# A change to a kernel

A Trainium2 kernel in Tile. Each change is traced through the code before it is run; then its result is given, and at the end why.

## The inputs

From the reference program:

~~~python
kernel_name = 'mk_adj_resnorm_d2_adj_64_948a06'
~~~

The reference program's inputs, by name, type and shape:

~~~text
x: float32 [128, 128, 64]
adj: float32 [128, 128, 128]
L0_gnn_W1: float32 [128, 192]
L0_gnn_b1: float32 [192]
L0_gnn_W2: float32 [192, 64]
L0_gnn_b2: float32 [64]
L1_gnn_W1: float32 [64, 64]
L1_gnn_b1: float32 [64]
L1_gnn_W2: float32 [64, 64]
L1_gnn_b2: float32 [64]
L1_gnn_W_ih: float32 [192, 64]
L1_gnn_b_ih: float32 [192]
L1_gnn_W_hh: float32 [192, 64]
L1_gnn_b_hh: float32 [192]
~~~

## The kernel

This version passes the check below.

~~~python
from contextlib import ExitStack
import concourse.bass as bass
import concourse.tile as tile
from concourse import mybir
from concourse.masks import make_identity, make_upper_triangular
from concourse._compat import with_exitstack
F32 = mybir.dt.float32
BF16 = mybir.dt.bfloat16
I32 = mybir.dt.int32
AF = mybir.ActivationFunctionType
ALU = mybir.AluOpType
AX = mybir.AxisListType
N = 128
F = 64
H = 192
HC = 96
G = 4
K = 64
W0 = 8
W1 = 4
C = 2
CH = 2
BIGR = 2.0 ** 23
EPS = 1e-5
PER = 100000
TIMETABLE = {
    "load": (-268618,), "masks": (-266066,), "ranks": (-232900, -232900), "degrees": (-257102, -254423),
    "turned": (-224742, -220574), "counts": (-234901,), "offsets": (-217678, -211964, -197704, -192380, -189932),
    "owners": (-35894, -35894), "places": (-179586, -177714),
    "pieces": (-221915, -212465, -212465, -212025, -212025, -210034, -207896, -206287, -204509, -201502, -201502),
    "others": (-93885, -63613), "values0": (-168677, -168312, -168312), "pick0": (-187243, -177588, -157318, -147219),
    "pick1": (-101562, -99096), "over0": (-86465, -86465), "over2": (-91716, -89070), "base0": (-71690,),
    "base1": (-115079,), "base2": (-74898,), "base3": (-66289,), "together0": (-90368, -86071, -54801),
    "sums0": (-16639, -16639, -6895), "joined0": (-42043,), "joined2": (-9054,),
    "together1": (-31159, -22707, -22707), "together2": (-54332, -29252, -26680), "sums2": (-10324, -7550, -6743),
    "together3": (-14410, -11697, -11388), "second": (1322, 1729, 6614, 12070, 12714, 14947), "turn": (17589, 19125),
    "message1": (22148, 22871), "message2": (24221, 25357), "message3": (34134, 47496),
    "gates": (52002, 52335, 59212, 59212, 60471, 61641),
    "update": (63484, 134926, 134926, 146356, 147450, 212137, 231447, 236648, 276814),
    "seed0": (-137838, -111380, -107532, -90909, -89996, -88760, -70167, -48540),
    "gather0": (-132826, -123102, -109699, -102053, -101463, -95122, -90696, -82750, -82750, -77811, -77618, -69952,
        -66122, -48012, -38905, -32104), "keep0": (-129922, -97944, -81962, -65602),
    "reduce": (-116740, -102949, -100299, -89511, -89215, -81357, -75312, -71801, -69013, -44762, -33692, -24596),
    "seed1": (-80653, -43141), "gather1": (-77673, -72671, -67801, -55447, -41338, -33923, -28108, -20295),
    "keep1": (-76545, -38998), "reduce1": (-70927, -59829, -52180, -31003, -23063, -16037),
}
SETUP = (-227883, -212853, -185033, -155144, -101231, 22249)
FIRST = {
    "load": (-236749, -176840), "masks": (-192323,), "ranks": (-160512, -153527), "degrees": (-172354, -159518),
    "turned": (-108605, -102394), "counts": (-146837,), "offsets": (-115482, -109556, -106790, -103472, -99536),
    "places": (-98687, -93949),
    "pieces": (-169807, -166786, -164278, -164278, -164278, -164278, -158634, -152826, -143767, -142875, -113691),
    "values0": (-148521, -139633, -130220), "pick0": (-141784, -133982, -133982, -103074), "pick1": (-92485, -74065),
    "over0": (-88306, -87641),
}
@with_exitstack
def adj_resnorm_kernel(
    ctx: ExitStack,
    tc: tile.TileContext,
    x: bass.AP,
    xT: bass.AP,
    adjT: bass.AP,
    w1: bass.AP,
    b1: bass.AP,
    w2: bass.AP,
    b2: bass.AP,
    g_w1: bass.AP,
    g_b1: bass.AP,
    g_w2: bass.AP,
    g_b2: bass.AP,
    w_ihT: bass.AP,
    b_ih: bass.AP,
    w_hhT: bass.AP,
    b_hh: bass.AP,
    out: bass.AP,
):
    nc = tc.nc
    NB = x.shape[1]
    ng = NB // G
    const = ctx.enter_context(tc.tile_pool(name="const", bufs=1))
    ident = const.tile([N, N], F32, name="ident")
    ident_h = const.tile([N, N], BF16, name="ident_h")
    minus = const.tile([N, N], BF16, name="minus")
    upper = const.tile([N, N], F32, name="upper")
    incl = const.tile([N, N], BF16, name="incl")
    incl2 = const.tile([N, N], BF16, name="incl2")
    strict = const.tile([N, N], BF16, name="strict")
    strict_w = const.tile([N, N], BF16, name="strict_w")
    halves = const.tile([N, 2], BF16, name="halves")
    ones_h = const.tile([N, N], BF16, name="ones_h")
    zeros = const.tile([N, 512], BF16, name="zeros")
    nhalf = const.tile([N, G], F32, name="nhalf")
    nseg_all = const.tile([N, NB], BF16, name="nseg_all")
    iota = const.tile([N, N], BF16, name="iota")
    step = const.tile([N, N], BF16, name="step")
    ramp = const.tile([N, W0 + W1, N], BF16, name="ramp")
    wab = const.tile([N, 2, H], F32, name="wab")
    wall = const.tile([N, 2 * H], F32, name="wall")
    w2c = const.tile([N, 2, F], F32, name="w2c")
    b1c = const.tile([N, 2], F32, name="b1c")
    b2bc = const.tile([N, F], F32, name="b2bc")
    NBI = H + 256 + F
    bias = const.tile([N, NBI], F32, name="bias")
    three = const.tile([N, NBI], BF16, name="three")
    bi = const.tile([N, H], F32, name="bi")
    b1r, bias3, gb2 = three[:, 0:H], three[:, H : H + 256], three[:, H + 256 : NBI]
    gw1 = const.tile([N, N], F32, name="gw1")
    gw2 = const.tile([N, N], F32, name="gw2")
    gb1 = const.tile([N, 1], F32, name="gb1")
    wm = const.tile([N, H], F32, name="wm")
    wx = const.tile([N, H], F32, name="wx")
    def each(t, n):
        return t.rearrange("p (o c) -> p o c", o=1).to_broadcast([t.shape[0], n, t.shape[1]])
    def three_rows(cs, piece, at):
        for c in range(3):
            nc.vector.tensor_copy(piece[:, cs], bias[:, cs])
            if c == 0:
                nc.vector.tensor_scalar(three[:, cs], piece[:, cs], at[:, c : c + 1], None, ALU.mult)
            else:
                nc.vector.scalar_tensor_tensor(
                    out=three[:, cs], in0=piece[:, cs], scalar=at[:, c : c + 1], in1=three[:, cs],
                    op0=ALU.mult, op1=ALU.add,
                )
            if c < 2:
                nc.vector.tensor_sub(bias[:, cs], bias[:, cs], piece[:, cs])
    def setup(ps_g, ps_w):
        def spread(t, src):
            nc.sync.dma_start(t, src.rearrange("(o n) -> o n", o=1).to_broadcast(list(t.shape)))
        for h in range(2):
            nc.sync.dma_start(wab[h * F : (h + 1) * F], w1.rearrange("(c f) h -> f c h", c=2))
        yield
        nc.vector.memset(bias, 0.0)
        nc.sync.dma_start(w2c[:, 0, :], w2[0:N])
        for h in range(2):
            nc.sync.dma_start(w2c[h * F : (h + 1) * F, 1, :], w2[N:H])
        spread(bias[0:3, 0:H], b1)
        spread(bias[F : F + 3, 0 : H - N], b1[N:H])
        spread(bias[F : F + 3, H - N : H], b1[0:N])
        nc.sync.dma_start(b1c[:, 0:1], b1[0:N].rearrange("(h o) -> h o", o=1))
        nc.sync.dma_start(b1c[0:F, 1:2], b1[N:H].rearrange("(h o) -> h o", o=1))
        make_identity(nc, ident)
        make_upper_triangular(nc, upper)
        nc.gpsimd.memset(nhalf, -0.5)
        for i in range(W0 + W1):
            nc.gpsimd.memset(ramp[:, i, :], 2.0 * i + 1.0)
        nc.vector.memset(ones_h, 1.0)
        nc.vector.memset(zeros, 0.0)
        nc.vector.memset(halves, 0.0)
        for h in range(2):
            nc.vector.memset(halves[h * K : (h + 1) * K, h : h + 1], 1.0)
        nc.vector.tensor_copy(ident_h, ident)
        nc.vector.tensor_scalar_mul(minus, ident, -1.0)
        nc.vector.tensor_sub(strict, upper, ident)
        nc.vector.scalar_tensor_tensor(out=incl2, in0=strict, scalar=2.0, in1=ident_h, op0=ALU.mult, op1=ALU.add)
        nc.vector.memset(incl2[0:K, K:N], 0.0)
        nc.vector.tensor_scalar_mul(strict_w, strict, -2.0 * W1)
        nc.vector.tensor_copy(incl, upper)
        nc.vector.tensor_copy(step, ident)
        nc.vector.tensor_sub(step[:, 1:N], ident[:, 1:N], ident[:, 0 : N - 1])
        at = const.tile([N, 3], F32, name="at")
        nc.vector.tensor_add(at, ident[:, 0:3], ident[:, F : F + 3])
        nc.vector.memset(gw1, 0.0)
        nc.vector.memset(gw2, 0.0)
        for i in range(3):
            p = ps_g.tile([N, 2, 512], F32, tag="g", name="pv")
            for c in range(2):
                nc.tensor.matmul(p[:, c, :], ones_h, zeros, start=True, stop=True)
        ips = ps_w.tile([N, N], F32, tag="w", name="ips")
        nc.tensor.matmul(ips, ones_h, strict, start=True, stop=True)
        yield
        nc.vector.tensor_add(wall[0:F, 0:H], wab[0:F, 0, :], wab[0:F, 1, :])
        nc.vector.tensor_scalar_mul(wall[0:F, H : 2 * H], wab[0:F, 1, :], -1.0)
        for o, c in ((0, slice(N, H)), (H - N, slice(0, N))):
            k = c.stop - c.start
            nc.vector.tensor_add(wall[F:N, o : o + k], wab[F:N, 0, c], wab[F:N, 1, c])
            nc.vector.tensor_scalar_mul(wall[F:N, H + o : H + o + k], wab[F:N, 1, c], -1.0)
        nc.vector.tensor_copy(iota, ips)
        yield
        piece = const.tile([N, NBI], BF16, name="piece")
        three_rows(slice(0, H), piece, at)
        yield
        for t, src in ((gw1, g_w1), (gw2, g_w2)):
            for h in range(2):
                nc.sync.dma_start(t[h * F : (h + 1) * F, h * F : (h + 1) * F], src)
        spread(bi, b_ih)
        spread(bias[:, H + F : H + 256], b_hh)
        spread(bias[:, H + 256 : NBI], g_b2)
        spread(b2bc, b2)
        for h in range(2):
            hs = slice(h * F, (h + 1) * F)
            nc.sync.dma_start(gb1[hs], g_b1.rearrange("(h o) -> h o", o=1))
            nc.sync.dma_start(wm[hs, 0:F], w_ihT[:, 128:H])
            nc.sync.dma_start(wm[hs, F:H], w_ihT[:, 0:128])
            nc.sync.dma_start(wx[hs, :], w_hhT)
        yield
        nc.vector.tensor_copy(bias[:, H : H + F], bi[:, 128:H])
        nc.vector.tensor_add(bias[:, H + F : 2 * H], bias[:, H + F : 2 * H], bi[:, 0:128])
        nc.vector.tensor_scalar_mul(bias[:, H + 256 : NBI], bias[:, H + 256 : NBI], 0.5)
        three_rows(slice(H, NBI), piece, at)
    def wide(t, n, w=F):
        return t.rearrange("p (g o) -> p g o", o=1).to_broadcast([N, n, w])
    def made(s, key, pool, shape, dtype, **how):
        if key not in s:
            s[key] = pool.tile(shape, dtype, **how)
        return s[key]
    def tail_parts(s, work, ps_w, n, store):
        name = s["name"]
        side = nc.vector if name == str(ng - 1) else nc.gpsimd
        def layernorm(y, tag, into):
            stats = work.tile([N, n, 6], F32, tag="st" + tag, name=f"stats{tag}_{name}")
            mv = work.tile([N, n, 2], F32, tag="mv" + tag, name=f"mv{tag}_{name}")
            for i in range(n):
                nc.vector.bn_stats(stats[:, i, :], y[:, i, :])
            for i in range(n):
                nc.vector.bn_aggr(mv[:, i, :], stats[:, i, :])
            yield
            ve = work.tile([N, n], F32, tag="ve" + tag, name=f"ve{tag}_{name}")
            nc.gpsimd.tensor_scalar(ve, mv[:, :, 1], EPS, None, ALU.add)
            nm = work.tile([N, n], F32, tag="nm" + tag, name=f"nm{tag}_{name}")
            nc.gpsimd.tensor_scalar(nm, mv[:, :, 0], -1.0, None, ALU.mult)
            rs = work.tile([N, n], F32, tag="rs" + tag, name=f"rs{tag}_{name}")
            nc.gpsimd.tensor_tensor(rs, ve, nhalf[:, 0:n], ALU.pow)
            yield
            nc.gpsimd.tensor_tensor(nm, nm, rs, ALU.mult)
            yield
            s[into] = work.tile([N, n, F], F32, tag=into, name=f"{into}_{name}")
            for i in range(n):
                nc.scalar.activation(
                    s[into][:, i, :], y[:, i, :], AF.Identity, bias=nm[:, i : i + 1], scale=rs[:, i : i + 1]
                )
        def filler(n):
            if name == str(ng - 1):
                p = s["spare"]
                for i in range(n):
                    nc.tensor.matmul(p, ones_h, zeros, start=True, stop=True)
        def second():
            ps = [ps_w.tile([N, 2, F], F32, tag="w", name=f"pw{name}") for h in range(2)]
            hm = s["hmT"]
            for i in range(n):
                nc.tensor.matmul(ps[i % 2][:, i // 2, :], hm[:, i // 2, i % 2, :], w2c[:, 0, :], start=i < 2, stop=False)
            yield
            for i in range(n):
                hs = slice(i % 2 * F, (i % 2 + 1) * F)
                nc.tensor.matmul(ps[i % 2][:, i // 2, :], hm[hs, i // 2, 2, :], w2c[hs, 1, :], start=False, stop=i >= 2)
            yield
            y = work.tile([N, n, F], F32, tag="y0", name=f"y0_{name}")
            for h in range(2):
                nc.vector.tensor_add(y[:, h:n:2, :], ps[h], s["t4"][:, h:n:2, :])
            filler(9)
            yield from layernorm(y, "0", "x1")
        def turn():
            p = ps_w.tile([N, 2, N], F32, tag="w", name=f"pt{name}")
            for i in range(2):
                nc.tensor.transpose(p[:, i, :], s["x1"][:, 2 * i : 2 * i + 2, :], ident)
            yield
            filler(2)
            s["x1T"] = work.tile([N, 2, N], F32, tag="x1T", name=f"x1T{name}")
            nc.scalar.copy(s["x1T"], p)
        def message1():
            p = ps_w.tile([N, 2, N], F32, tag="w", name=f"pm{name}")
            nc.tensor.matmul(p, gw1, s["x1T"], start=True, stop=True)
            yield
            filler(2)
            s["m1"] = work.tile([N, 2, N], F32, tag="m1", name=f"m1_{name}")
            nc.scalar.activation(s["m1"], p, AF.Relu, bias=gb1)
        def message2():
            p = ps_w.tile([N, n, F], F32, tag="w", name=f"pn{name}")
            nc.tensor.matmul(p, ones_h, each(gb2, n), start=True, stop=False)
            for i in range(2):
                nc.tensor.matmul(p[:, 2 * i : 2 * i + 2, :], s["m1"][:, i, :], gw2, start=False, stop=i == 1)
            yield
            filler(1)
            s["m2"] = work.tile([N, n, F], F32, tag="m2", name=f"m2_{name}")
            nc.scalar.activation(s["m2"], p, AF.Relu)
        def message3():
            p = ps_w.tile([N, 2, N], F32, tag="w", name=f"pa{name}")
            for i in range(2):
                for h in range(2):
                    nc.tensor.matmul(
                        p[h * F : (h + 1) * F, i, :], s["m2"][:, 2 * i + h, :], s["adjT"][:, 2 * i + h, :],
                        start=True, stop=True,
                    )
            yield
            filler(1)
            s["mT"] = work.tile([N, 2, N], F32, tag="mT", name=f"mT{name}")
            nc.scalar.activation(s["mT"], p, AF.Relu)
        def gates():
            ps = [ps_w.tile([N, 2, 256], F32, tag="w", name=f"pg{name}") for h in range(2)]
            hs = [slice(h * F, (h + 1) * F) for h in range(2)]
            for h in range(2):
                nc.tensor.matmul(ps[h], ones_h[hs[h]], each(bias3[hs[h]], 2), start=True, stop=False)
            for i in range(2):
                for h in range(2):
                    nc.tensor.matmul(ps[h][:, i, F:256], s["x1T"][hs[h], i, :], wx[hs[h]], start=False, stop=False)
                for h in range(2):
                    nc.tensor.matmul(ps[h][:, i, 0:H], s["mT"][hs[h], i, :], wm[hs[h]], start=False, stop=i == 1)
                yield
            s["rz"] = work.tile([N, n, 128], F32, tag="rz", name=f"rz{name}")
            s["n"] = work.tile([N, n, F], F32, tag="n", name=f"n_{name}")
            t = work.tile([N, n, F], F32, tag="rh", name=f"rh{name}")
            for h in range(2):
                gs = slice(h, n, 2)
                nc.scalar.activation(s["rz"][:, gs], ps[h][:, :, F:H], AF.Sigmoid)
                yield
                nc.vector.tensor_mul(t[:, gs], s["rz"][:, gs, 0:F], ps[h][:, :, H:256])
                nc.vector.tensor_add(s["n"][:, gs], ps[h][:, :, 0:F], t[:, gs])
                yield
        def update():
            t = work.tile([N, n, F], F32, tag="tn", name=f"tn{name}")
            nc.scalar.activation(t, s["n"], AF.Tanh)
            yield
            a = work.tile([N, n, F], F32, tag="ua", name=f"ua{name}")
            side.tensor_tensor(a, s["x1"], t, ALU.subtract)
            yield
            b = work.tile([N, n, F], F32, tag="ub", name=f"ub{name}")
            side.tensor_tensor(b, a, s["rz"][:, :, F:128], ALU.mult)
            yield
            c = work.tile([N, n, F], F32, tag="uc", name=f"uc{name}")
            side.tensor_tensor(c, b, t, ALU.add)
            yield
            y = work.tile([N, n, F], F32, tag="y1", name=f"y1_{name}")
            side.tensor_tensor(y, c, s["x1"], ALU.add)
            yield
            yield from layernorm(y, "1", "o")
            store(s["o"])
        parts = {"second": second, "turn": turn, "message1": message1, "message2": message2, "message3": message3}
        parts["gates"] = gates
        parts["update"] = update
        return parts
    with ExitStack() as fast:
        loads = fast.enter_context(tc.tile_pool(name="loads", bufs=4))
        prep = fast.enter_context(tc.tile_pool(name="prep", bufs=2))
        main = fast.enter_context(tc.tile_pool(name="main", bufs=4))
        work = fast.enter_context(tc.tile_pool(name="work", bufs=2))
        ps_g = fast.enter_context(tc.tile_pool(name="ps_g", bufs=3, space=bass.MemoryType.PSUM))
        ps_w = fast.enter_context(tc.tile_pool(name="ps_w", bufs=2, space=bass.MemoryType.PSUM))
        def loading(s):
            def part():
                g = s["g"]
                gs = slice(g * G, (g + 1) * G)
                s["adjT"] = loads.tile([N, G, N], F32, tag="adjT", name=f"adjT{g}")
                nc.sync.dma_start(s["adjT"], adjT[:, gs, :])
                if g == 0:
                    yield
                s["xT"] = loads.tile([N, 2, N], F32, tag="xT", name=f"xT{g}")
                for h in range(2):
                    nc.sync.dma_start(s["xT"][h * F : (h + 1) * F], xT[:, g * G + h : (g + 1) * G : 2, :])
                s["x"] = loads.tile([N, G, F], F32, tag="x", name=f"x{g}")
                nc.sync.dma_start(s["x"], x[:, gs, :])
                yield
            return part
        def prep_parts(s):
            g = s["g"]
            def masks():
                s["maskT"] = prep.tile([N, G, N], BF16, tag="maskT", name=f"maskT{g}", bufs=3)
                nc.gpsimd.tensor_scalar(s["maskT"], s["adjT"], 0.0, None, ALU.is_gt)
                yield
            def ranks():
                p = ps_w.tile([N, G, N], F32, tag="w", name=f"pc{g}")
                nc.tensor.matmul(p, incl2, s["maskT"], start=True, stop=True)
                yield
                s["rankT"] = prep.tile([N, G, N], BF16, tag="rankT", name=f"rankT{g}")
                nc.scalar.copy(s["rankT"], p)
            def degrees():
                p = ps_w.tile([N, G, 2], F32, tag="w", name=f"pd{g}")
                for i in range(G):
                    nc.tensor.matmul(p[:, i, :], s["maskT"][:, i, :], halves, start=True, stop=True)
                yield
                s["deg"] = prep.tile([N, G], F32, tag="deg", name=f"deg{g}", bufs=3)
                nc.vector.tensor_reduce(s["deg"], p, AX.X, ALU.add)
                s["larger"] = prep.tile([N, G], F32, tag="larger", name=f"larger{g}")
                nc.vector.tensor_reduce(s["larger"], p, AX.X, ALU.max)
            def counts():
                up = prep.tile([N, G], F32, tag="up", name=f"up{g}")
                less = (W1 - 1) / (2.0 * W1)
                nc.gpsimd.tensor_scalar(up, s["larger"], 1.0 / W1, less - float(W0) / W1, ALU.mult, ALU.add)
                rnd = prep.tile([N, G], F32, tag="rnd", name=f"rnd{g}")
                nc.gpsimd.tensor_scalar(rnd, up, less, BIGR, ALU.max, ALU.add)
                s["nseg"] = nseg_all[:, g * G : (g + 1) * G]
                nc.gpsimd.tensor_scalar(s["nseg"], rnd, BIGR, None, ALU.subtract)
                tot = prep.tile([N, G], F32, tag="tot", name=f"tot{g}")
                nc.gpsimd.tensor_scalar(tot, s["nseg"], 2.0 * W1, 2.0 * W0, ALU.mult, ALU.add)
                s["npad"] = prep.tile([N, G], F32, tag="npad", name=f"npad{g}")
                nc.gpsimd.tensor_tensor(s["npad"], tot, s["deg"], ALU.subtract)
                yield
            def offsets():
                p = ps_w.tile([N, 2, G], F32, tag="w", name=f"po{g}")
                for c, m in enumerate((strict, incl)):
                    nc.tensor.matmul(p[:, c, :], m, s["nseg"], start=True, stop=True)
                yield
                off = prep.tile([N, G], F32, tag="off", name=f"off{g}")
                nc.scalar.copy(off, p[:, 1, :])
                s["woff"] = prep.tile([N, G], BF16, tag="woff", name=f"woff{g}")
                nc.scalar.mul(s["woff"], p[:, 0, :], 2.0 * W1)
                yield
                s["till"] = prep.tile([N, G, N], BF16, tag="till", name=f"till{g}")
                for i in range(G):
                    nc.gpsimd.tensor_scalar(s["till"][:, i, :], iota, off[:, i : i + 1], None, ALU.is_lt)
                yield
                p = s["po"] = ps_w.tile([N, G, N], F32, tag="w", name=f"pp{g}")
                nc.tensor.matmul(p, step, s["till"], start=True, stop=True)
                yield
                s["own"] = prep.tile([N, G, N], BF16, tag="own", name=f"own{g}")
                nc.scalar.copy(s["own"], s["po"])
                s["own32"] = prep.tile([N, G, N], F32, tag="own32", name=f"own32_{g}")
                nc.scalar.copy(s["own32"], s["po"])
            def others():
                s["t4"] = prep.tile([N, G, F], F32, tag="t4", name=f"t4_{g}", bufs=3)
                nc.gpsimd.tensor_tensor(s["t4"], each(b2bc, G), wide(s["deg"], G), ALU.mult)
                yield
                nc.gpsimd.tensor_tensor(s["t4"], s["t4"], s["x"], ALU.add)
            def turned():
                p = ps_w.tile([N, G, N], BF16, tag="w", name=f"pr{g}")
                for i in range(G):
                    nc.tensor.transpose(p[:, i, :], s["rankT"][:, i, :], ident_h)
                yield
                s["rank"] = prep.tile([N, G, N], BF16, tag="rank", name=f"rank{g}")
                nc.scalar.copy(s["rank"], p)
            def owners():
                p = ps_w.tile([N, G, N], BF16, tag="w", name=f"pq{g}")
                for i in range(G):
                    nc.tensor.transpose(p[:, i, :], s["own"][:, i, :], ident_h)
                yield
                s["ownT"] = prep.tile([N, G, N], F32, tag="ownT", name=f"ownT{g}")
                nc.scalar.copy(s["ownT"], p)
            def places():
                p = ps_w.tile([N, G, N], F32, tag="w", name=f"ps{g}")
                nc.tensor.matmul(
                    p, ones_h, strict_w.rearrange("p (o n) -> p o n", o=1).to_broadcast([N, G, N]), start=True, stop=False
                )
                for i in range(G):
                    nc.tensor.matmul(
                        p[:, i, :], s["woff"][:, i : i + 1].to_broadcast([N, N]), s["own"][:, i, :], start=False, stop=False
                    )
                    nc.tensor.matmul(p[:, i, :], s["rank"][:, i, :], s["own"][:, i, :], start=False, stop=i == G - 1)
                yield
                s["place"] = prep.tile([N, G, N], BF16, tag="place", name=f"place{g}")
                nc.scalar.copy(s["place"], p)
            def equal(name, rows, src, first):
                n = rows.stop - rows.start
                nc.vector.tensor_tensor(
                    s[name][:, rows],
                    s[src].rearrange("p (o g) n -> p o g n", o=1).to_broadcast([N, n, G, N]),
                    ramp[:, first : first + n].rearrange("p (n o) r -> p n o r", o=1).to_broadcast([N, n, G, N]),
                    ALU.is_equal,
                )
            def pick0():
                s["pick0"] = prep.tile([N, W0, G, N], BF16, tag="pick0", name=f"pick0_{g}")
                for a in range(0, W0, 2 * C):
                    equal("pick0", slice(a, a + 2 * C), "rankT", a)
                    yield
                v = s["pick0"].rearrange("p (q h c) g n -> p q h c g n", q=2, h=2)
                for q in range(2):
                    nc.vector.tensor_tensor(v[:, q, 1], v[:, q, 1], v[:, q, 0], ALU.subtract)
                    yield
            def pick1():
                s["pick1"] = prep.tile([N, 2 * W1 - 1, G, N], BF16, tag="pick1", name=f"pick1_{g}")
                equal("pick1", slice(0, W1), "place", W0)
                yield
                p = s["pick1"]
                nc.vector.tensor_tensor(p[:, W1:], p[:, 1:W1], p[:, 0 : W1 - 1], ALU.subtract)
                yield
            def projected(ps, cols):
                for i in range(2):
                    for h in range(2):
                        ks = slice(h * F, (h + 1) * F)
                        nc.tensor.matmul(
                            ps[h][:, i, :], s["xT"][ks, i, :], wall[ks, cols], start=i == 0, stop=False,
                            skip_group_check=True,
                        )
            def values():
                ps = [ps_w.tile([N, 2, H], F32, tag="w", name=f"pu{g}") for h in range(2)]
                projected(ps, slice(0, H))
                for h in range(2):
                    ks = slice(h * F, (h + 1) * F)
                    nc.tensor.matmul(ps[h], ones_h[ks], each(b1r[ks], 2), start=False, stop=True, skip_group_check=True)
                yield
                for h in range(2):
                    u = made(s, "u", prep, [N, G, H], F32, tag="u", name=f"u{g}")
                    nc.scalar.copy(u[:, h::2, :], ps[h])
                    yield
            def pieces():
                p = ps_g.tile([N, 2, 512], F32, tag="g", name="pv")
                ps = [view(p)[:, h] for h in range(2)]
                projected(ps, slice(H, 2 * H))
                yield
                b = [prep.tile([N, G, H], BF16, tag=f"b{c}", name=f"b{c}_{g}") for c in range(3)]
                s["b0"], s["b1"], s["b2"] = b
                for c in range(3):
                    for h in range(2):
                        nc.scalar.copy(b[c][:, h::2, :], ps[h])
                        yield
                    for h in range(2 if c < 2 else 0):
                        nc.tensor.matmul(
                            ps[h], minus, b[c][:, h::2, :], start=False, stop=c == 1, skip_group_check=True
                        )
                        yield
            return {
                "masks": masks, "ranks": ranks, "degrees": degrees, "counts": counts, "offsets": offsets,
                "turned": turned, "owners": owners, "places": places, "pieces": pieces, "others": others,
                "pick0": pick0, "pick1": pick1, "values0": values,
            }
        nu = (W0 // C, W1)
        order = [(i, k) for i in range(G) for k in range(nu[0])], [(q, k) for q in range(G // 2) for k in range(nu[1])]
        def view(p):
            return p[:, :, 0 : C * H].rearrange("p c (b h) -> p c b h", b=C)
        def seeds(s, t):
            def part():
                for i, k in order[t]:
                    if k % (CH, W1)[t]:
                        continue
                    p = s["pv", t, i, k // CH if t == 0 else 0] = ps_g.tile([N, 2, 512], F32, tag="g", name="pv")
                    v = view(p)
                    if t:
                        src = s["us", i].rearrange("p (c b) h -> p c b h", c=1)
                    else:
                        src = s["u"][:, i, :].rearrange("p (c b h) -> p c b h", c=1, b=1)
                    nc.scalar.copy(v, src.to_broadcast(list(v.shape)))
                    yield
            return part
        def over(s, i0):
            def part():
                g = s["g"]
                p = ps_w.tile([N, 2, H], F32, tag="w", name=f"pz{g}")
                for i in range(2):
                    nc.tensor.matmul(
                        p[:, i, :], s["own32"][:, i0 + i, :], s["u"][:, i0 + i, :], start=True, stop=True
                    )
                yield
                us = main.tile([N, 2, H], F32, tag="us", name=f"us{g}")
                s["us", i0 // 2] = us
                nc.scalar.copy(us, p)
            return part
        def gathers(s, t):
            def part():
                for i, k in order[t]:
                    v = view(s["pv", t, i, k // CH if t == 0 else 0])
                    for j in range(C):
                        pick, gr = (s["pick1"][:, k and W1 - 1 + k, 2 * i + j, :], 2 * i + j) if t else (s["pick0"][:, C * k + j, i, :], i)
                        for c in range(3):
                            for h in range(2):
                                ks = slice(h * K, (h + 1) * K)
                                nc.tensor.matmul(
                                    v[:, h, j, :], pick[ks], s[f"b{c}"][ks, gr, :],
                                    start=False, stop=c == 2, skip_group_check=True,
                                )
                    yield
            return part
        def kept(s, t, i):
            if t:
                return s["acc1", i]
            return s["acc0", i // 2][:, i % 2]
        def keeps(s, t):
            def part():
                for i in range((G, G // 2)[t]):
                    if t:
                        s["acc1", i] = main.tile([N, 2, C, H], F32, tag="acc1", name=f"acc1_{s['g']}")
                    else:
                        made(s, ("acc0", i // 2), main, [N, 2, 2, C, H], F32, tag="acc0", name=f"acc0_{s['g']}")
                    nc.scalar.activation(kept(s, t, i), view(s["pv", t, i, 0]), AF.Relu)
                    yield
            return part
        def adds(s, t):
            def part():
                for i, k in order[t]:
                    if k:
                        a = kept(s, t, i)
                        nc.vector.scalar_tensor_tensor(
                            out=a, in0=view(s["pv", t, i, k // CH if t == 0 else 0]), scalar=0.0, in1=a,
                            op0=ALU.max, op1=ALU.add,
                        )
                        yield
            return part
        def base(s, i):
            def part():
                nb = s["nb", i] = main.tile([N, H], F32, tag="nb", name=f"nb{s['g']}")
                nc.scalar.activation(nb, s["u"][:, i, :], AF.Relu, scale=s["npad"][:, i : i + 1])
                yield
            return part
        def together(s, i):
            def part():
                f = kept(s, 0, i)
                nc.gpsimd.tensor_tensor(f[:, 0], f[:, 0], f[:, 1], ALU.add)
                yield
                nc.gpsimd.tensor_tensor(f[:, 0, 0], f[:, 0, 0], f[:, 0, 1], ALU.add)
                yield
                fs = made(s, ("fs", i // 2), main, [N, 2, H], F32, tag="fs", name=f"fs{s['g']}")
                nc.gpsimd.tensor_tensor(fs[:, i % 2], f[:, 0, 0], s["nb", i], ALU.subtract)
                yield
            return part
        def joined(s, q):
            def part():
                f = kept(s, 1, q)
                nc.gpsimd.tensor_tensor(f[:, 0], f[:, 0], f[:, 1], ALU.add)
                yield
            return part
        def sums(s, i0):
            def part():
                g, q = s["g"], i0 // 2
                p = ps_w.tile([N, 3, N], F32, tag="w", name=f"ph{g}")
                fs = s["fs", q].rearrange("p b h -> p (b h)")
                for i, c in ((0, 0), (1, 2), (2, 1)):
                    nc.tensor.matmul(
                        p[:, i, :], fs[:, c * N : (c + 1) * N], ident, start=i == 0, stop=False, is_transpose=True,
                        skip_group_check=True,
                    )
                yield
                a = kept(s, 1, q)
                for i in range(2):
                    nc.tensor.matmul(
                        p[:, i, :], a[:, 0, i, i * F : i * F + N], s["ownT"][:, i0 + i, :], start=False, stop=True,
                        skip_group_check=True,
                    )
                for i in range(2):
                    nc.tensor.matmul(
                        p[i * F : (i + 1) * F, 2, :], a[:, 0, i, (1 - i) * N : (1 - i) * N + F], s["ownT"][:, i0 + i, :],
                        start=False, stop=True, skip_group_check=True,
                    )
                yield
                hmT = made(s, "hmT", main, [N, 2, 3, N], F32, tag="hmT", name=f"hmT{g}", bufs=2)
                nc.scalar.copy(hmT[:, q], p)
            return part
        def spare(s):
            def part():
                s["spare"] = ps_g.tile([N, 2, 512], F32, tag="g", name="spare")[:, 0, :]
                yield
            return part
        states = [{"g": g, "name": str(g)} for g in range(ng)]
        def storer(g):
            return lambda o: nc.sync.dma_start(out[:, g * G : (g + 1) * G, :], o)
        plan = {}
        name, g, run = "setup", -1, setup(ps_g, ps_w)
        for t in SETUP:
            plan.setdefault(t, []).append(run)
        for g in range(ng):
            s = states[g]
            parts = {"load": loading(s), **prep_parts(s), **tail_parts(s, work, ps_w, G, storer(g))}
            for t in range(2):
                parts.update({f"seed{t}": seeds(s, t), f"gather{t}": gathers(s, t), f"keep{t}": keeps(s, t)})
                parts["reduce" if t == 0 else "reduce1"] = adds(s, t)
            if g == ng - 1:
                parts["spare"] = spare(s)
            for i in range(G):
                parts.update({f"base{i}": base(s, i), f"together{i}": together(s, i)})
            for i in (0, 2):
                parts.update({f"over{i}": over(s, i), f"sums{i}": sums(s, i), f"joined{i}": joined(s, i // 2)})
            if g == ng - 1:
                plan.setdefault(g * PER + TIMETABLE["reduce"][-1] + 1, []).append(parts["spare"]())
            for name, times in TIMETABLE.items():
                if g == 0 and name in FIRST:
                    times = FIRST[name] + times[len(FIRST[name]) :]
                run = parts[name]()
                for t in times:
                    plan.setdefault(g * PER + t, []).append(run)
        with tc.manual_schedule():
            for t in sorted(plan):
                for run in plan[t]:
                    next(run, None)
    with ExitStack() as slow:
        one = slow.enter_context(tc.tile_pool(name="one", bufs=1))
        ps_o = slow.enter_context(tc.tile_pool(name="ps_o", bufs=1, space=bass.MemoryType.PSUM))
        ps_t = slow.enter_context(tc.tile_pool(name="ps_t", bufs=2, space=bass.MemoryType.PSUM))
        pt = ps_o.tile([1, NB], F32, name="pt")
        nc.tensor.matmul(pt, ones_h[:, 0:1], nseg_all, start=True, stop=True)
        most = one.tile([1, 1], F32, name="most")
        nc.vector.tensor_reduce(most, pt, AX.X, ALU.max)
        most_i = one.tile([1, 1], I32, name="most_i")
        nc.vector.tensor_copy(most_i, most)
        flag = nc.values_load(most_i, min_val=0, max_val=N * N)
        with tc.If(flag > N):
            with tc.For_i(0, NB, 1) as b:
                bs = bass.ds(b, 1)
                s = {"name": "d", "adjT": one.tile([N, G, N], F32, name="d_adjT")}
                hmT = s["hmT"] = one.tile([N, 2, 3, N], F32, name="d_hmT")
                s["t4"] = one.tile([N, G, F], F32, name="d_t4")
                for t in (s["adjT"], hmT, s["t4"]):
                    nc.vector.memset(t, 0.0)
                nc.sync.dma_start(s["adjT"][:, 0:1], adjT[:, bs, :])
                s["x"] = one.tile([N, 1, F], F32, name="d_x")
                nc.sync.dma_start(s["x"], x[:, bs, :])
                dxT = one.tile([F, 1, N], F32, name="d_xT")
                nc.sync.dma_start(dxT, xT[:, bs, :])
                maskT = one.tile([N, N], BF16, name="d_maskT")
                nc.vector.tensor_scalar(maskT, s["adjT"][:, 0, :], 0.0, None, ALU.is_gt)
                pm = ps_o.tile([N, N], BF16, tag="m", name="d_pm")
                nc.tensor.transpose(pm, maskT, ident_h)
                mask = one.tile([N, N], BF16, name="d_mask")
                nc.vector.tensor_copy(mask, pm)
                deg = one.tile([N, 1], F32, name="d_deg")
                nc.vector.tensor_reduce(deg, mask, AX.X, ALU.add)
                pd = ps_o.tile([N, N], F32, tag="d", name="d_pd")
                nc.tensor.matmul(pd, ones_h, maskT, start=True, stop=True)
                degb = one.tile([N, N], F32, name="d_degb")
                nc.vector.tensor_copy(degb, pd)
                cs = [slice(0, N), slice(0, F)]
                u, nu, v, total = [], [], [], []
                for c in range(2):
                    k = cs[c].stop
                    for what, at in ((u, c * N), (v, H + c * N)):
                        p = ps_o.tile([N, N], F32, tag="d", name="d_p")
                        nc.tensor.matmul(p[cs[c]], wall[0:F, at : at + k], dxT[:, 0, :], start=True, stop=True)
                        t = one.tile([k, N], F32, name=f"d_uv{at}")
                        if at < H:
                            nc.vector.tensor_scalar(t, p[cs[c]], b1c[cs[c], c : c + 1], None, ALU.add)
                        else:
                            nc.vector.tensor_copy(t, p[cs[c]])
                        what.append(t)
                    t = one.tile([k, N], F32, name=f"d_nu{c}")
                    nc.vector.tensor_scalar_mul(t, u[c], -1.0)
                    nu.append(t)
                    total.append(one.tile([k, N], F32, name=f"d_acc{c}"))
                for j in range(N):
                    m = ps_o.tile([N, N], F32, tag="j", name="d_m", bufs=3)
                    nc.tensor.matmul(m, ident_h[:, j : j + 1].to_broadcast([N, N]), mask, start=True, stop=True)
                    for c in range(2):
                        o = one.tile([cs[c].stop, N], F32, tag=f"junk{c}", name="d_junk", bufs=2)
                        nc.vector.scalar_tensor_tensor(
                            out=o, in0=v[c], scalar=nu[c][:, j : j + 1], in1=m[cs[c]],
                            op0=ALU.max, op1=ALU.mult, accum_out=total[c][:, j : j + 1],
                        )
                for c in range(2):
                    t = one.tile([cs[c].stop, N], F32, tag=f"nd{c}", name="d_nd")
                    nc.vector.tensor_mul(t, u[c], degb[cs[c]])
                    nc.vector.tensor_add(t, t, total[c])
                    nc.vector.tensor_copy(hmT[cs[c], 0, 2 * c, :], t)
                nc.vector.scalar_tensor_tensor(
                    out=s["t4"][:, 0, :], in0=b2bc, scalar=deg, in1=s["x"][:, 0, :], op0=ALU.mult, op1=ALU.add
                )
                for part in tail_parts(s, one, ps_t, G, lambda o: nc.sync.dma_start(out[:, bs, :], o[:, 0:1])).values():
                    for _ in part():
                        pass
def kernel(**inputs):
    import numpy as np
    import concourse.bacc as bacc
    from concourse.bass_utils import run_bass_kernel_spmd
    a = {name: np.asarray(v) for name, v in inputs.items()}
    order = np.argsort([bin(i).count("1") % 2 for i in range(N)], kind="stable")
    a["x"] = a["x"][:, order]
    a["adj"] = a["adj"][:, order][:, :, order]
    laid = [
        ("x", a["x"].transpose(1, 0, 2)),
        ("xT", a["x"].transpose(2, 0, 1)),
        ("adjT", a["adj"].transpose(2, 0, 1)),
        ("w1", a["L0_gnn_W1"]),
        ("b1", a["L0_gnn_b1"]),
        ("w2", a["L0_gnn_W2"]),
        ("b2", a["L0_gnn_b2"]),
        ("g_w1", a["L1_gnn_W1"]),
        ("g_b1", a["L1_gnn_b1"]),
        ("g_w2", a["L1_gnn_W2"]),
        ("g_b2", a["L1_gnn_b2"]),
        ("w_ihT", a["L1_gnn_W_ih"].T),
        ("b_ih", a["L1_gnn_b_ih"]),
        ("w_hhT", a["L1_gnn_W_hh"].T),
        ("b_hh", a["L1_gnn_b_hh"]),
    ]
    nc = bacc.Bacc("TRN2", target_bir_lowering=False, num_devices=1)
    arrays, args = {}, []
    for name, v in laid:
        v = np.ascontiguousarray(v)
        arrays[f"in_{name}_dram"] = v
        args.append(
            nc.dram_tensor(f"in_{name}_dram", v.shape, mybir.dt.from_np(v.dtype), kind="ExternalInput").ap()
        )
    nb = a["x"].shape[0]
    args.append(nc.dram_tensor("out_dram", (N, nb, F), F32, kind="ExternalOutput").ap())
    with tile.TileContext(nc) as tc:
        adj_resnorm_kernel(tc, *args)
    r = run_bass_kernel_spmd(nc, [arrays], core_ids=[0])
    return np.ascontiguousarray(r.results[0]["out_dram"].transpose(1, 0, 2)[:, np.argsort(order)])
~~~

## The check

Each version is built for the chip and then run in the instruction-level simulator with its race detector on. The run must end, and the outputs must be finite and agree with the reference within bounds. A version can fail by a data race, a semaphore race, a deadlock, NaN or inf, wrong values, a read of memory that it has not written, or a refusal by the build. The simulator fills memory that was never written with NaN and refuses most reads of bytes that still belong to an earlier tile. Tile gives a tile its slot at its first write; tiles of one tag take their slots in the order in which the code first writes them, while other ready work may be reordered; a deadlock over slots is found when the kernel is built.

## Change 1, to the kernel above

~~~diff
--- before.py
+++ after.py
@@ -24,34 +24,34 @@
 EPS = 1e-5
 PER = 100000
 TIMETABLE = {
-    "load": (-268618,), "masks": (-266066,), "ranks": (-232900, -232900), "degrees": (-257102, -254423),
-    "turned": (-224742, -220574), "counts": (-234901,), "offsets": (-217678, -211964, -197704, -192380, -189932),
-    "owners": (-35894, -35894), "places": (-179586, -177714),
-    "pieces": (-221915, -212465, -212465, -212025, -212025, -210034, -207896, -206287, -204509, -201502, -201502),
-    "others": (-93885, -63613), "values0": (-168677, -168312, -168312), "pick0": (-187243, -177588, -157318, -147219),
-    "pick1": (-101562, -99096), "over0": (-86465, -86465), "over2": (-91716, -89070), "base0": (-71690,),
-    "base1": (-115079,), "base2": (-74898,), "base3": (-66289,), "together0": (-90368, -86071, -54801),
-    "sums0": (-16639, -16639, -6895), "joined0": (-42043,), "joined2": (-9054,),
-    "together1": (-31159, -22707, -22707), "together2": (-54332, -29252, -26680), "sums2": (-10324, -7550, -6743),
-    "together3": (-14410, -11697, -11388), "second": (1322, 1729, 6614, 12070, 12714, 14947), "turn": (17589, 19125),
-    "message1": (22148, 22871), "message2": (24221, 25357), "message3": (34134, 47496),
-    "gates": (52002, 52335, 59212, 59212, 60471, 61641),
-    "update": (63484, 134926, 134926, 146356, 147450, 212137, 231447, 236648, 276814),
-    "seed0": (-137838, -111380, -107532, -90909, -89996, -88760, -70167, -48540),
-    "gather0": (-132826, -123102, -109699, -102053, -101463, -95122, -90696, -82750, -82750, -77811, -77618, -69952,
-        -66122, -48012, -38905, -32104), "keep0": (-129922, -97944, -81962, -65602),
-    "reduce": (-116740, -102949, -100299, -89511, -89215, -81357, -75312, -71801, -69013, -44762, -33692, -24596),
-    "seed1": (-80653, -43141), "gather1": (-77673, -72671, -67801, -55447, -41338, -33923, -28108, -20295),
-    "keep1": (-76545, -38998), "reduce1": (-70927, -59829, -52180, -31003, -23063, -16037),
+    "load": (-267461,), "masks": (-265818,), "ranks": (-237896, -232684), "degrees": (-265222, -257521),
+    "turned": (-231549, -225747), "counts": (-239482,), "offsets": (-221550, -213750, -204946, -198023, -194671),
+    "owners": (-41593, -38591), "places": (-187279, -186415),
+    "pieces": (-225907, -214342, -213296, -213036, -212099, -211739, -211739, -211117, -209329, -207693, -205565),
+    "others": (-118434, -58619), "values0": (-174541, -170553, -168136),
+    "pick0": (-189417, -183923, -162136, -156277), "pick1": (-108846, -104745), "over0": (-89935, -89935),
+    "over2": (-95284, -92978), "base0": (-68304,), "base1": (-72399,), "base2": (-83885,), "base3": (-74898,),
+    "together0": (-95088, -76907, -44507), "sums0": (-19812, -13451, -11960, -10058), "joined0": (-34125,),
+    "joined2": (-10568,), "together1": (-39808, -38898, -36490), "together2": (-44154, -44154, -44034),
+    "sums2": (-12965, -10018, -8883, -5893), "together3": (-28578, -28578, -26617),
+    "second": (-5502, -4400, -4122, 11424, 11424, 11424), "turn": (12174, 12615), "message1": (12795, 14320),
+    "message2": (18236, 22852), "message3": (30418, 44297), "gates": (49870, 49870, 55130, 57282, 57818, 57818),
+    "update": (62463, 117060, 142675, 149215, 150755, 189123, 200159, 250387, 280080),
+    "seed0": (-139521, -112608, -110866, -97489, -95028, -91963, -76479, -52026),
+    "gather0": (-137786, -126253, -111324, -108276, -108276, -98626, -94388, -88416, -88013, -87057, -84963, -74613,
+        -70818, -61298, -43675, -36164), "keep0": (-132390, -100421, -87870, -65710),
+    "reduce": (-125072, -108905, -106523, -97429, -94278, -88276, -78218, -76556, -71965, -43782, -40764, -31193),
+    "seed1": (-87223, -45306), "gather1": (-86606, -77929, -72346, -64238, -45279, -38876, -33752, -25665),
+    "keep1": (-79951, -41492), "reduce1": (-73072, -65441, -56900, -36815, -27958, -20451),
 }
-SETUP = (-227883, -212853, -185033, -155144, -101231, 22249)
+SETUP = (-235559, -228693, -207596, -163039, -119413, 11730)
 FIRST = {
-    "load": (-236749, -176840), "masks": (-192323,), "ranks": (-160512, -153527), "degrees": (-172354, -159518),
-    "turned": (-108605, -102394), "counts": (-146837,), "offsets": (-115482, -109556, -106790, -103472, -99536),
-    "places": (-98687, -93949),
-    "pieces": (-169807, -166786, -164278, -164278, -164278, -164278, -158634, -152826, -143767, -142875, -113691),
-    "values0": (-148521, -139633, -130220), "pick0": (-141784, -133982, -133982, -103074), "pick1": (-92485, -74065),
-    "over0": (-88306, -87641),
+    "load": (-250962, -189469), "masks": (-181764,), "ranks": (-180920, -173935), "degrees": (-169129, -160934),
+    "turned": (-113251, -112059), "counts": (-144810,), "offsets": (-132823, -123928, -113053, -112101, -105718),
+    "places": (-103277, -97999),
+    "pieces": (-175399, -171037, -169573, -169430, -168821, -165646, -161535, -151439, -147689, -147226, -120179),
+    "values0": (-147318, -142860, -139166), "pick0": (-157214, -130224, -130224, -126245), "pick1": (-97486, -78011),
+    "over0": (-91500, -91500),
 }
 @with_exitstack
 def adj_resnorm_kernel(
@@ -611,6 +611,7 @@
                         p[:, i, :], a[:, 0, i, i * F : i * F + N], s["ownT"][:, i0 + i, :], start=False, stop=True,
                         skip_group_check=True,
                     )
+                yield
                 for i in range(2):
                     nc.tensor.matmul(
                         p[i * F : (i + 1) * F, 2, :], a[:, 0, i, (1 - i) * N : (1 - i) * N + F], s["ownT"][:, i0 + i, :],
~~~

### Trace

1. The hunks.
- Hunk 1 replaces every number in `TIMETABLE`, `SETUP` and `FIRST`. These are sort keys only: `for t in sorted(plan)` calls `next(run, None)`, so the hunk alters code order under `manual_schedule`. It touches tags `w` (2 slots), `g` (3 slots of two banks) and all `loads`/`prep`/`main`/`work` tags. `sums0` and `sums2` go from three entries to four.
- Hunk 2 adds a `yield` in `sums` between the matmuls into `p[:, 0:2]` and those into `p[:, 2]`. No shape or operand changes.

2. Does every generator get enough calls? `sums` now needs four: transposes, two matmuls, two matmuls, copy. Its lists have four. `update` has nine entries for tanh, a, b, c, y, stats, ve, nm, activation with store. `second` has 6, `gates` 6, `pieces` 11, `offsets` 5, `seed0` 8, `gather0` 16, `reduce` 12, `gather1` 8, `reduce1` 6. Group 0 `load` has two because of `if g == 0: yield`; later groups need one. No tail is dropped.

3. Setup against group 0. Call 2 (-228693) builds `incl2`, `halves` and `minus`; call 3 (-207596) builds `wall` and `iota`; call 4 (-163039) builds `b1r`; call 5 (-119413) loads `b2bc`, `gw1` and `wx`; call 6 (11730) builds `bias3` and `gb2`.
- The first readers are `ranks` -180920, `pieces` -175399, `values0` -147318, `others` -118434 (only 979 after `b2bc`), `message1` 12795 and `message2` 18236. Each follows its writer.

4. Group 0 data order. `load` -250962/-189469, `masks` -181764, `degrees` -169129/-160934, `counts` -144810, `offsets` -132823, with `till` -113053, `pp` -112101 and `own` -105718; `turned` ends -112059, and `places` runs -103277/-97999.
- `pick1` starts -97486, after `place`. Its difference rows come at -78011, and the first gather that needs one (k=1) is at -77929. That is after, by 82.
- `seed0` at -139521 reads `u[:, 0]`. `values` copies even graphs at -142860 and odd ones at -139166; graph 1 is first seeded at -110866. Closed.
- `gather0` at -137786 needs `b2` for an even graph. That is call 10 of `pieces`, -147226. Odd graphs' `b2` comes at -120179, before graph 1's first gather at -108276.
- `pick0` rows 0–3 come at -157214, rows 4–7 and the rows 2–3 subtraction at -130224, rows 6–7 at -126245. Gathers k=1 (-126253), k=2 (-111324) and k=3 (-108276) follow what they read.

5. Accumulate-and-read order. For i=0: gather -137786, keep -132390, gather -126253, reduce -125072; gather -111324, reduce -108905, gather -108276, reduce -106523.
- Middle, i=2: -88013, keep -87870, -87057, reduce -78218; -84963, reduce -76556, -74613, reduce -71965.
- Last, i=3: -70818, keep -65710, -61298, reduce -43782; -43675, reduce -40764, -36164, reduce -31193.
- t=1: -86606, keep -79951, -77929, reduce -73072, -72346, -65441, -64238, -56900; then -45279, keep -41492, -38876, -36815, -33752, -27958, -25665, -20451. Every running sum is read before the next gather changes it.

6. Tag `g`, three slots, one period. Lifetimes: T0 -139521..-125072, T1 -112608..-106523, T2 -110866..-97429, T3 -97489..-88276, T4 -95028..-78218, T5 -91963..-71965, S0 -87223..-56900, T6 -76479..-43782, T7 -52026..-31193, S1 -45306..-20451; the next group's `pieces` tile -125907..-105565.
- Could a fourth tile start while three live? At -139521: previous T7 (to -131193), previous S1 (to -120451), T0: three. At -125907: previous S1, T0, pieces: three. At -110866: pieces, T1, T2. At -91963: T3, T4, T5. At -87223 T3 is gone. At -76479 T4 is gone. At -45306: T6, T7, S1. Never four.
- Group 0's pieces tile, -175399..-120179, meets T0 and group 1's pieces tile at -125907: three. `spare` is made at -31192 and first written in `second` of the last group, when the rest are done.

7. Tag `w`, two slots, times modulo 100000: pp 1977–5329, over2 4716–7022, over0 10065, turn 12174–12615, places 12721–13585, message1 12795–14320, message2 18236–22852, values 25459–29447 and 25459–31864, message3 30418–44297, degrees 34778–42479, gates (two) 49870–57818, owners 58407–61409, ranks 62104–67316, turned 68451–74253, offsets 78450–86250, sums0 80188–89942, sums2 87035–94107, second (two) 94498–95878. At most two live.
- The longer `sums` lifetime is the tight place: sums2 starts at 87035, after offsets' copies at 86250. No third tile comes between its PE stages.
- Start-up: ranks1 -137896..-132684 with offsets0 -132823..-123928; turned1 -131549..-125747; turned0 -113251..-112059 with pp0 -112101..-105718; places0 ..-97999 with pp1 -98023..-94671; over2 -95284. Two each time.

8. Slot reuse in SBUF. With two slots, last read minus first write must stay below 200000.
- `b0`: -214342 to -25665, 188677. `npad`: -239482 to -68304, 171178. `own`: 153078. `pick0`: 153253. `x1`: 11424 to 150755. `y1`: 150755 to 280080.
- `nb` uses four per group with four slots: the next group's first write is base2 at 16115, after the last read at -26617. `adjT` with four slots spans about 298000 of 400000. `deg` and `t4` have three slots and fit.

9. The new `yield`. `start=i == 0` on the first transpose clears the bank's bits; the fp32 transposes then set their columns, and later matmuls with `start=False` add. The Trainium skill's PSUM page ties this to bits of that bank and quadrants, so work in other banks between stages cannot disturb it; `p` keeps its slot until the copy. Operands: `joined0` -34125 before -13451; `joined2` -10568 before sums2's first matmuls at -10018; `ownT` -38591; `fs` done by -26617 before -12965. Copies at -10058 and -5893 precede `second` at -5502.

10. Tail: x1 11424, turn 12174, m1 14320, m2 22852, mT 44297, gates 49870, n 57818, tanh 62463. Ordered.

11. Forecast: no missing key, reversed dependency or over-subscribed slot was found. The riskiest access is the split `sums` group under two `w` slots; it is closed by `"sums2": (-12965, -10018, -8883, -5893)` falling after the offsets copy and after `joined2`. A pass is expected.

Verdict before the run: it passes the check (chance of passing: 95 in 100).

### Result

The version passed the check. It also gave the right result on a Trainium2 chip.

## Why change 1 passed

A near version deadlocked:

~~~text
DeadlockException: Deadlock detected!
Tile adjT4_1012 (needed by I-1013, InstDMACopy from kernel.py::337) is waiting for a slot of tag 'adjT' of pool 'loads' (bufs=4); all of that tag's slots are held by adjT0_116, adjT1_107, adjT2_326, adjT3_474.
Tile pu1_401 (needed by I-403, InstMatmult from kernel.py::462) is waiting for a slot of tag 'w' of pool 'ps_w' (bufs=2); all of that tag's slots are held by pu1_400, pz0_296.
If the tiles on a line above must be live at the same time, raise bufs= for their tag or give some of them another tag.
  line 761, in kernel: with tile.TileContext(nc) as tc:
~~~

From that version to this one:

~~~diff
--- before.py
+++ after.py
@@ -23,29 +23,34 @@
 BIGR = 2.0 ** 23
 EPS = 1e-5
-PER = 10000
+PER = 100000
 TIMETABLE = {
-    "load": (-19000,), "masks": (-7000,), "ranks": (-2500, -2500), "degrees": (-5000, -4800), "turned": (-1200, -1000),
-    "counts": (-3000,), "offsets": (-800, -700, 500, 600, 700), "owners": (13600, 13800),
-    "places": (4500, 4800), "pieces": (2200, 2300, 2301, 2302, 2303, 2304, 2305, 2306, 2307, 2308, 2309), "others": (14000, 15000),
-    "values0": (-900, -850, -800),
-    "pick0": (-500, 2500, 4600, 5000), "pick1": (5000, 6300),
-    "over0": (7500,), "over2": (12000,),
-    "base0": (8000,), "base1": (8100,), "base2": (8200,), "base3": (8300,),
-    "together0": (14000, 14100, 14200), "sums0": (18100, 18150, 18170, 18200), "joined0": (15500,), "joined2": (19500,),
-    "together1": (15500, 15700, 15900), "together2": (17400, 17500, 17600), "sums2": (19600, 19700, 19750, 19800),
-    "together3": (19100, 19200, 19300),
-    "second": (20000, 20500, 20600, 20700, 20800, 20900), "turn": (21000, 21050), "message1": (21100, 21150),
-    "message2": (21200, 21250), "message3": (21300, 22000), "gates": (26000, 26200, 26400, 26600, 26700, 26800),
-    "update": (28000, 28100, 29000, 30000, 33000, 38000, 44000, 48000, 60000),
-    "seed0": (8400, 9400, 10900, 11900, 13400, 14400, 15900, 16900), "gather0": (8500, 9000, 9500, 10000, 11000, 11500, 12000, 12500, 13500, 14000, 14500, 15000, 16000, 16500, 17000, 17500), "keep0": (8750, 11250, 13750, 16250), "reduce": (9250, 9750, 10250, 11750, 12250, 12750, 14250, 14750, 15250, 16750, 17250, 17750),
-    "seed1": (12200, 17200), "gather1": (12300, 12700, 13100, 13500, 17300, 17700, 18100, 18500), "keep1": (12500, 17500), "reduce1": (12900, 13300, 13700, 17900, 18300, 18700),
+    "load": (-267461,), "masks": (-265818,), "ranks": (-237896, -232684), "degrees": (-265222, -257521),
+    "turned": (-231549, -225747), "counts": (-239482,), "offsets": (-221550, -213750, -204946, -198023, -194671),
+    "owners": (-41593, -38591), "places": (-187279, -186415),
+    "pieces": (-225907, -214342, -213296, -213036, -212099, -211739, -211739, -211117, -209329, -207693, -205565),
+    "others": (-118434, -58619), "values0": (-174541, -170553, -168136),
+    "pick0": (-189417, -183923, -162136, -156277), "pick1": (-108846, -104745), "over0": (-89935, -89935),
+    "over2": (-95284, -92978), "base0": (-68304,), "base1": (-72399,), "base2": (-83885,), "base3": (-74898,),
+    "together0": (-95088, -76907, -44507), "sums0": (-19812, -13451, -11960, -10058), "joined0": (-34125,),
+    "joined2": (-10568,), "together1": (-39808, -38898, -36490), "together2": (-44154, -44154, -44034),
+    "sums2": (-12965, -10018, -8883, -5893), "together3": (-28578, -28578, -26617),
+    "second": (-5502, -4400, -4122, 11424, 11424, 11424), "turn": (12174, 12615), "message1": (12795, 14320),
+    "message2": (18236, 22852), "message3": (30418, 44297), "gates": (49870, 49870, 55130, 57282, 57818, 57818),
+    "update": (62463, 117060, 142675, 149215, 150755, 189123, 200159, 250387, 280080),
+    "seed0": (-139521, -112608, -110866, -97489, -95028, -91963, -76479, -52026),
+    "gather0": (-137786, -126253, -111324, -108276, -108276, -98626, -94388, -88416, -88013, -87057, -84963, -74613,
+        -70818, -61298, -43675, -36164), "keep0": (-132390, -100421, -87870, -65710),
+    "reduce": (-125072, -108905, -106523, -97429, -94278, -88276, -78218, -76556, -71965, -43782, -40764, -31193),
+    "seed1": (-87223, -45306), "gather1": (-86606, -77929, -72346, -64238, -45279, -38876, -33752, -25665),
+    "keep1": (-79951, -41492), "reduce1": (-73072, -65441, -56900, -36815, -27958, -20451),
 }
-SETUP = (-8001, -7999, -7610, -7370, -700, -690)
+SETUP = (-235559, -228693, -207596, -163039, -119413, 11730)
 FIRST = {
-    "load": (-8000, -7998), "masks": (-7580,), "ranks": (-7520, -7515), "degrees": (-7389, -7388), "counts": (-7387,),
-    "offsets": (-7372, -7371, -7370, -7369, -7369), "turned": (-7359, -7358),
-    "values0": (-7368, -7367, -7367), "pieces": (-7366, -7365, -7364, -7364, -7363, -7363, -7363, -7363, -7363, -7363, -7363),
-    "places": (-7357, -7356), "pick0": (-7512, -7365, -7364, -7364),
-    "pick1": (-7352, -7352), "over0": (-7349,),
+    "load": (-250962, -189469), "masks": (-181764,), "ranks": (-180920, -173935), "degrees": (-169129, -160934),
+    "turned": (-113251, -112059), "counts": (-144810,), "offsets": (-132823, -123928, -113053, -112101, -105718),
+    "places": (-103277, -97999),
+    "pieces": (-175399, -171037, -169573, -169430, -168821, -165646, -161535, -151439, -147689, -147226, -120179),
+    "values0": (-147318, -142860, -139166), "pick0": (-157214, -130224, -130224, -126245), "pick1": (-97486, -78011),
+    "over0": (-91500, -91500),
 }
 @with_exitstack
@@ -522,6 +527,8 @@
                         p[:, i, :], s["own32"][:, i0 + i, :], s["u"][:, i0 + i, :], start=True, stop=True
                     )
-                s["us", i0 // 2] = p
-                yield
+                yield
+                us = main.tile([N, 2, H], F32, tag="us", name=f"us{g}")
+                s["us", i0 // 2] = us
+                nc.scalar.copy(us, p)
             return part
         def gathers(s, t):
~~~

The tightest resource is tag `w`, with two slots. `values` takes both at once: `ps = [ps_w.tile([N, 2, H], F32, tag="w", ...) for h in range(2)]`. No other `w` tile may live across that point.

The line that keeps this true is `nc.scalar.copy(us, p)` in `over`. It moves the result to an SBUF tile of `main`, so the PSUM slot frees at once. The new times then place `over2` at 4716 to 7022 and `over0` at 10065 (modulo 100000), with `values0` from 25459 to 31864.

The near version had `s["us", i0 // 2] = p`, so `pz0_296` kept its slot from -7349 until `seed1` at 12200. Group 1's `values0` began at 9100 and took the other slot as `pu1_400`. `pu1_401` then had none, as the message states. The copy that would free `pz0_296` stands after the copies of `pu1` on the same scalar queue, so the wait is circular.

The `adjT4_1012` line is likely a consequence. There, group 4's load stood at 21000, before `message3` at 21300 read `adjT0`. Here it is 132539 against 30418. With the new times and `p` still held, `over2` would span 4716 to 54694, across `values0` (not run).

The rule on live slots comes from the message.

The trace in hindsight. No step's conclusion is found false; step 11 is loose in one detail, since the first `sums2` call (-12965) precedes `joined2` (-10568), and only the later calls, which alone use its result, follow it, as step 9 says. Step 7 decided it: recounted, the `w` lifetimes never exceed two, and the two-tile uses (`values`, `gates`, `second`) start with both slots free. It rests on `over2` ending at 7022 and `over0` at 10065, which hold because of the copy into `us`; the trace used these ends without quoting that line. Step 6's count for tag `g` also recomputes to at most three, and step 8's spans (188677, 171178, 153078, 153253) are right. Step 11 called the split `sums` group the riskiest; the near run points rather at `over` against `values`. The passing result settles the slot order, and the chip run supports the split accumulation of step 9.

To carry over. When a timetable of code order is replaced, recount for each PSUM tag the interval from a tile's first write to its last read, above all where one part takes every slot of the tag at once.
